# A change to a kernel

A Trainium2 kernel in raw Bass. Each change is traced through the code before it is run; then its result is given, and at the end why.

## The kernel

This version passes the check below. Parts that the changes do not touch are left out, as marked.

~~~python
from contextlib import ExitStack
import concourse.bass as bass
from concourse import mybir
F32 = mybir.dt.float32
F32R = mybir.dt.float32r
BF16 = mybir.dt.bfloat16
ALU = mybir.AluOpType
ACT = mybir.ActivationFunctionType
AX = mybir.AxisListType
P = 128
D = 512
T = 256
H = 16
DH = D // H
C = D // P
QT = T // P
BK = 512
KT = BK // P
HG = H // C
HP = 2 * HG
STEPS = HP * QT
ROWS = 3 * DH
# ... lines 23 to 28 stand in the diff
WEIGHT_STEPS = 7
FAR = 3.0e38
def need(engine, semaphore, value):
    if not isinstance(value, int) or value > 0:
# ... lines 33 to 39 stand in the diff
    LAST = HALVES + 2
    with ExitStack() as stack:
        def sem(name):
            return stack.enter_context(nc.semaphore(name))
# ... lines 44 to 46 left out
        def sb(name, shape, dtype, at=None):
            size = 1
            for n in shape[1:]:
                size *= n
            size = (size * (2 if dtype == BF16 else 4) + 31) // 32 * 32
            if at is None:
                at = place[0]
                place[0] += size
            return nc.alloc_sbuf_tensor_at(name, shape, dtype, offset=at)
        ident = sb("ident", [P, P], F32)
        small = sb("small", [P, 128], F32)
        o_acc_at = place[0]
# ... lines 59 to 83 left out
        weight_scales = sb("weight_scales", [P, 2 * IT], F32)
        probs_at = place[0]
        probs = sb("probs", [P, KT, 2, BK], F32)
        k_stack_at = place[0]
# ... lines 88 to 94 stand in the diff
        late = k_stack_at + 4 * H * BK
        wk_raw = sb("wk_raw", [P, C, D], F32, at=late)
        wv_raw = sb("wv_raw", [P, C, D], F32, at=late + 8192)
        wq_raw = sb("wq_raw", [P, C, D], F32, at=late + 16384)
        normed = sb("normed", [P, QT, D], F32, at=late + 24576)
        normed_t = sb("normed_t", [P, C, T], F32, at=late + 28672)
        spot = [wk_at]
        def over(name, shape, dtype=F32, at=None):
            size = 4 if dtype == F32 else 2
            for n in shape[1:]:
                size *= n
            if at is None:
                at = spot[0]
                spot[0] += size
# ... lines 109 to 115 stand in the diff
        cos_sb = over("cos_sb", [P, T])
        sin_sb = over("sin_sb", [P, T])
        mask_sb = over("mask_sb", [P, QT, T])
        ident_bf = over("ident_bf", [P, P], BF16)
# ... lines 120 to 131 stand in the diff
        masked = [over(f"masked{i}", [P, QT, T]) for i in range(2)]
        att = [over(f"att{i}", [P, QT, T]) for i in range(2)]
        att_t = [over(f"att_t{i}", [P, QT, T]) for i in range(2)]
# ... lines 135 to 155 stand in the diff
        ps_out = psum("ps_out")
        turn_banks = [ps_tile[:, i, :].bitcast(BF16) for i in range(2)]
# ... lines 158 to 163 left out
        w_lo_made = sem("w_lo_made")
        ctx_hi_made = sem("ctx_hi_made")
        ctx_lo_made = sem("ctx_lo_made")
# ... lines 167 to 169 left out
        q_projected = sem("q_projected")
# ... lines 171 to 174 left out
        zeroed = sem("zeroed")
        ones_made = sem("ones_made")
# ... lines 177 to 185 left out
        tile_summed = sem("tile_summed")
        unit_scored = sem("unit_scored")
# ... lines 188 to 203 left out
        chain = sem("chain")
        root_asked = sem("root_asked")
        root_taken = sem("root_taken")
        out_divided = sem("out_divided")
# ... lines 208 to 219 stand in the diff
        blocks_zeroed = sem("blocks_zeroed")
        blocks_turned = sem("blocks_turned")
        attended_projected = sem("attended_projected")
        x1_made = sem("x1_made")
        normed1_made = sem("normed1_made")
        normed1_turned = sem("normed1_turned")
        normed1_t_made = sem("normed1_t_made")
# ... lines 227 to 242 left out
        head_used = sem("head_used")
# ... lines 244 to 249 stand in the diff
        amax_made = sem("amax_made")
        down_quantised = sem("down_quantised")
# ... lines 252 to 268 stand in the diff
        def halves(engine, body):
# ... lines 270 to 279 left out
        def turn_groups():
            groups = []
            for turn in turns:
                last = groups[-1] if groups else []
                if last and len(last) < 8 and last[0][1] is turn[1] and last[0][3] == turn[3]:
                    last.append(turn)
                else:
# ... lines 287 to 293 stand in the diff
            _, dst, t, c = turn_groups()[n][0]
            return dst[:, c, P * t:P * (t + len(turn_groups()[n]))]
# ... lines 296 to 306 left out
        def in_range(h, first, last):
            return not isinstance(h, int) or first <= h <= last
# ... lines 309 to 311 left out
        def _(sync):
# ... lines 313 to 320 left out
            for r, part in enumerate((q_hi, q_lo, q_hi)):
                for j in range(HG):
                    sync.dma_start(q_stack[DH * r:DH * (r + 1), j::HG, :].bitcast(F32),
                                   part[DH * j:DH * (j + 1), :, :].bitcast(F32)).then_inc(q_stacked, 16)
# ... lines 325 to 329 left out
            def half(h, r, m):
# ... lines 331 to 336 stand in the diff
                    sync.dma_start(ctx_raw[:], ctx[nxt]).then_inc(ctx_landed, 16)
                eta = r % 2
                if in_range(h, 2, HALVES + 1):
                    done = h - 2
                    sync.wait_ge(stats_turned, done + 1)
                    sync.dma_start(turned_dram[:], stats_t[:]).then_inc(turned_stored, 16)
                    sync.wait_ge(turned_stored, 16 * (done + 1))
# ... lines 344 to 386 left out
            for i in range(4):
                for late in range(2):
                    sync.wait_ge(k_stacked[late][i], 3 * HG // 2 * 16 * ((HALVES - 1 - i) // 4 + 1))
            sync.dma_start(x1[:], x).then_inc(x_again, 16)
            sync.wait_ge(blocks_zeroed, 1)
            sync.dma_start(down_sb[0][:], wq_down).then_inc(attn_landed, 16)
            for k in range(2):
                rows = slice(L * k, L * (k + 1))
                for dst, w, first in ((0, wq_up_c, 0), (0, wq_up_e, DH // 2), (1, wk_up_c, 0),
# ... lines 396 to 418 stand in the diff
                nc.gpsimd.tensor_tensor(ctx_lo[parity][:, c, :], ctx_raw[:, c, :],
                                        ctx_hi[parity][:, c, :].bitcast(F32), ALU.subtract
# ... lines 421 to 426 stand in the diff
                        group = 2 * (h - 3) + a
# ... lines 428 to 430 left out
                        if isinstance(h, int) and h == 3 and a == 0:
                            pool.wait_ge(zeroed, 1)
# ... lines 433 to 443 left out
        def _(act):
            act.wait_ge(root_asked, 1)
            nc.scalar.activation(small[:, 4:6], small[:, 2:4], ACT.Sqrt).then_inc(root_taken, 1)
            def half(h, r, m):
# ... lines 448 to 450 left out
                for s in range(STEPS):
# ... lines 452 to 458 left out
                    if in_range(h, 1, HALVES):
# ... lines 460 to 464 left out
                        nc.scalar.activation(ps_tile[:, s % 2, :], ps_tile[:, s % 2, :], ACT.Exp,
                                             bias=block_neg_max[:, eta, s:s + 1],
                                             accum_out=block_sum[:, eta, s:s + 1]).then_inc(tile_summed, 1)
                    if s == 1 and in_range(h, 2, HALVES + 1):
# ... lines 469 to 471 left out
                        nc.scalar.activation(stats[:, 4:6, :], diffs[:], ACT.Exp).then_inc(diffs_exped, 1)
            halves(act, half)
# ... lines 474 to 488 stand in the diff
                if h < H:
                    for t in range(QT):
# ... lines 491 to 495 left out
                if h > 0:
                    act.wait_ge(head_turned, h)
                    need(act, head_used, h - 2)
# ... lines 499 to 509 stand in the diff
                nc.scalar.activation(silu[:, it, :], hidden_bank(it)[:, it % 2, 0:T], ACT.Silu,
                                     scale=small[:, 64 + it:65 + it]).then_inc(silu_made, 1)
        @block.vector
        def _(dve):
            steps = [0]
            def own(instruction):
                steps[0] += 1
                instruction.then_inc(chain, 1)
                dve.wait_ge(chain, steps[0])
            def split_high(blk, parity, c):
# ... lines 520 to 551 stand in the diff
                dve.wait_ge(landed, 16)
                nc.vector.tensor_copy(hi[:], raw[:]).then_inc(w_hi_made, 1)
                dve.wait_ge(w_hi_made, i + 1)
                nc.vector.tensor_tensor(lo[:], raw[:], hi[:].bitcast(F32), ALU.subtract
                                        ).then_inc(w_lo_made, 1)
# ... lines 557 to 562 left out
            dve.wait_ge(q_projected, 1)
# ... lines 564 to 567 left out
            nc.vector.tensor_copy(q_hi[:], q_nat[:]).then_inc(q_hi_made, 1)
# ... lines 569 to 583 stand in the diff
                own(nc.vector.tensor_scalar(scale, scale, 1.0 / QMAX, None, ALU.mult))
                own(nc.vector.reciprocal(small[:, 100:100 + tiles], scale))
# ... lines 586 to 616 left out
            def half(h, r, m):
# ... lines 618 to 620 left out
                for s in range(STEPS):
# ... lines 622 to 658 left out
                    if s == 6 and in_range(h, 2, HALVES + 1):
# ... lines 660 to 665 left out
                        dve.wait_ge(sums_scaled, 2 * (done + 1))
                        nc.vector.tensor_tensor(row_sum[:, eta, :], sum_parts[:, 0, :], sum_parts[:, 1, :],
                                                ALU.add).then_inc(sums_updated, 1)
                    if s == 8 and isinstance(h, int) and h == HALVES + 1:
                        dve.wait_ge(sums_updated, HALVES)
                        dve.wait_ge(turned_stored, 16 * HALVES)
# ... lines 672 to 682 stand in the diff
                        weight_step(m, 3 * (r - 1) + s - 14 + r)
                    if r % 2 == 1 and s in (1, 3, 7, 11) and in_range(h, 1, HALVES - 3):
                        split_high(2 * m + r // 2 + 1, (r // 2 + 1) % 2, (1, 3, 7, 11).index(s))
            def weight_step(m, k):
                largest, scale, inverse = small[:, 11:12], small[:, 12:13], small[:, 10:11]
# ... lines 688 to 708 left out
            add_out(2 * HALVES - 1, C - 1)
# ... lines 710 to 721 stand in the diff
                    own(nc.vector.tensor_scalar(turned[rows, e:e + DH // 2:2], w[rows, e + 1:e + DH // 2:2], -1.0,
# ... lines 723 to 733 stand in the diff
            for b in range(2):
                own(nc.vector.memset(att_t[b][:, 1, 0:P], 0.0))
            for i, scale in ((0, DH ** -0.5), (1, 1.0)):
# ... lines 737 to 741 left out
                for c in range(C):
                    last = nc.vector.scalar_tensor_tensor(rot_turned[:, c, :],
# ... lines 744 to 746 left out
                if i == 0:
                    for j in range(HG):
                        rows = slice(DH * j, DH * (j + 1))
                        last = nc.vector.tensor_tensor(q_masked[rows, j, :, :], rot_plain[rows, :, :],
# ... lines 751 to 755 left out
            for h in range(H + 1):
# ... lines 757 to 766 left out
                if h > 0:
# ... lines 768 to 772 left out
                    for t in range(QT):
                        nc.vector.tensor_scalar(att[b][:, t, 0:P * (t + 1)], att[b][:, t, 0:P * (t + 1)],
                                                head_stats(h - 1, 2, t), None, ALU.mult).then_inc(head_normed, 1)
# ... lines 776 to 817 stand in the diff
            pe.wait_ge(tokens_landed, 32)
# ... lines 819 to 834 left out
            def k_piece(h, r, m, s):
                a, i = s // 4, s % 4
                if s == 0:
                    pe.wait_ge(ctx_lo_made, C * (2 * m + r // 2 + 1))
                if i == 0:
                    need(pe, v_made, 2 * (h - 2) + a + 1)
                    if isinstance(h, int) and h == 0:
                        pe.wait_ge(w_lo_made, 1)
                        pe.wait_ge(q_scaled, 1)
                    elif isinstance(h, int) and h == 1:
                        pe.wait_ge(k_lo_made, 2 * (h - 1) + a + 1)
                chunk = 2 * (r % 2) + a
                for n in range(SPLIT[i], SPLIT[i + 1]):
                    c, w, z = order[n]
                    last = nc.tensor.matmul(ps_proj[:, a, :], (wk_hi, wk_lo)[w][:, c, P * chunk:P * (chunk + 1)],
                                            (ctx_hi, ctx_lo)[z][r // 2 % 2][:, c, :],
                                            start=(n == 0), stop=(n == len(order) - 1))
                if i == 3:
                    last.then_inc(k_projected, 1)
            def v_piece(h, r, m, s, k_before):
# ... lines 855 to 863 left out
                for n in range(SPLIT[i], SPLIT[i + 1]):
                    c, z, w = order[n]
                    last = nc.tensor.matmul(ps_proj[:, a, :],
                                            (ctx_hi, ctx_lo)[z][r // 2 % 2][:, c, P * tile:P * (tile + 1)],
                                            (wv_hi, wv_lo)[w][:, c, :],
# ... lines 869 to 876 stand in the diff
                        if s % STEPS in (0, 2 * QT):
                            pe.wait_ge(k_stacked[s // (2 * QT)][back], stacked_count(r, m, 1))
# ... lines 879 to 886 left out
                    if in_range(h, 3, LAST):
                        unit = STEPS * (h - 3) + s
                        back = (r - 3) % 4
                        if s == 0:
                            pe.wait_ge(rows_landed[(r - 3) % 2], 32 * (2 * m + (r - 3) // 2 + 1))
                            if isinstance(h, int) and h == 3:
                                pe.wait_ge(ones_made, 2)
                        need(pe, unit_exped, unit - 1)
                        a, kt, jp = s // 8, s % 8 // 2, s % 2
                        for j in range(2):
                            head = HP * (back % 2) + HG * a + 2 * jp + j
                            last = nc.tensor.matmul(ps_unit[:, s % 2, T * j:T * (j + 1)],
# ... lines 899 to 905 stand in the diff
                    if s % 4 == 3:
# ... lines 907 to 925 left out
                last.then_inc(pair_used, 1)
# ... lines 927 to 949 stand in the diff
                        last = nc.tensor.transpose(
                            ps_unit[:, c // 2, T * (c % 2) + P * t:T * (c % 2) + P * (t + 1)],
                            rows[:, t, P * c:P * (c + 1)], ident[:])
                last.then_inc(done, 1)
# ... lines 954 to 965 stand in the diff
                            last = nc.tensor.matmul(banks[:, lc // 2, T * (lc % 2):T * (lc % 2 + 1)],
# ... lines 967 to 1020 left out
            for t in range(QT):
# ... lines 1022 to 1035 stand in the diff
                    for c in range(C):
                        last = nc.tensor.matmul(hidden_bank(it)[:, it % 2, T * k:T * (k + 1)],
# ... lines 1038 to 1056 stand in the diff
    angle = (np.arange(T, dtype=np.float32)[:, None] * inv[None, :]).astype(np.float32)
    angle = np.concatenate((angle, angle), axis=1).T
    cos = np.concatenate((np.ones((DH // 2, T), np.float32), np.cos(angle)))
    sin = np.concatenate((np.zeros((DH // 2, T), np.float32), np.sin(angle)))
    return np.tile(cos, (HG, 1)).astype(np.float32), np.tile(sin, (HG, 1)).astype(np.float32)
def kernel(**inputs):
# ... lines 1063 to 1071 left out
    cos, sin = rope_tables()
# ... lines 1073 to 1088 left out
    aps = {n: nc.dram_tensor(f"in_{n}", v.shape, F32, kind="ExternalInput").ap() for n, v in arrays.items()}
    turned = nc.dram_tensor("turned_stats", (P, 6 * STEPS), F32, kind="Internal").ap()
# ... lines 1091 to 1099 stand in the diff
~~~

## The check

Each version is built for the chip and then run in the instruction-level simulator with its race detector on. The run must end, and the outputs must be finite and agree with the reference within bounds. A version can fail by a data race, a semaphore race, a deadlock, NaN or inf, wrong values, a read of memory that it has not written, or a refusal by the build. The simulator fills memory that was never written with NaN and refuses most reads of bytes that still belong to an earlier tile. The race detector takes semaphore waits and drains, with what follows from them, as order. Queue order serves between TensorE's matmuls and transposes, except in the row-tile case below; on another engine it does not order a compute instruction's write after an earlier compute instruction's read, whatever the distance. It also counts as data races, when nothing orders them, two engines on one PSUM bank and 32-partition quadrant, reads included; two matmuls from different row tiles of one tiling mode into one bank and quadrant; and two Pool instructions in which different Q7 cores both read or both write the same 16 partitions, the cores being counted from each operand's start partition. A wait on an engine's compute instruction covers its earlier compute instructions. Most reads of SBUF or PSUM bytes last written under another tensor's name are refused, padding included.

## Change 1, to the kernel above

~~~diff
--- before.py
+++ after.py
@@ -23,6 +23,7 @@
 L = 64
 I = 1408
 IT = I // P
+HIDDEN_PARTS = ((0, 3), (3, 7), (7, IT))
 QMAX = 127.0
 ROUND = 1.5 * 2 ** 23
 EPS = 1e-5
@@ -33,7 +34,7 @@
         engine.wait_ge(semaphore, value)
 def perceiver_layer(nc, x, ctx, wq, wk, wv, wo, wq_down, wk_down, wv_down, wq_up_c, wq_up_e, wk_up_c, wk_up_e,
                     wv_up, wc, clip_x, clip_down, w_gate_up, w_down, identity, cos, sin, mask, turned_dram,
-                    rows_dram, inverse_dram, integers_dram, out):
+                    rows_dram, inverse_dram, integers_dram, scales_dram, out):
     NB = ctx.shape[0]
     HALVES = 2 * NB
     ROUNDS = (2, (HALVES - 3) // 4)
@@ -88,7 +89,6 @@
         k_stack = [sb(f"k_stack{i}", [P, H, BK], F32R) for i in range(2)]
         assert place[0] <= nc.sbuf_usable_end, (place[0], nc.sbuf_usable_end)
         tokens = sb("tokens", [P, QT, D], F32, at=probs_at)
-        square = sb("square", [P, QT, D], F32, at=probs_at + 4096)
         q_nat = sb("q_nat", [P, C, T], F32, at=probs_at + 4096)
         q_hi = sb("q_hi", [P, C, T], F32R, at=probs_at + 8192)
         q_lo = sb("q_lo", [P, C, T], F32R, at=probs_at + 12288)
@@ -109,7 +109,10 @@
             return sb(name, shape, dtype, at=at)
         wo_sb = over("wo_sb", [P, C, D])
         down_at = spot[0]
-        down_sb = [over(f"down_sb{i}", [P, C, H * L]) for i in range(3)]
+        v_down_at = probs_at + 6 * C * I
+        down_sb = [over("down_sb0", [P, C, H * L]), over("down_sb1", [P, C, H * L]),
+                   over("down_sb2", [P, C, H * L], at=v_down_at)]
+        gate_t = over("gate_t", [P, C, I], BF16)
         wc_sb = over("wc_sb", [P, C, D])
         up_sb = [over(f"up_sb{i}", [P, 2 * DH]) for i in range(3)]
         turn_sb = [over(f"turn_sb{i}", [P, 2 * DH]) for i in range(2)]
@@ -120,12 +123,14 @@
         assert spot[0] <= k_hi_at
         spot[0] = k_hi_at
         x1 = over("x1", [P, QT, D])
-        square1 = over("square1", [P, QT, D])
-        rot_plain = over("rot_plain", [P, C, T], at=spot[0] - 4096)
+        rot_plain = over("rot_plain", [P, C, T])
         rot_turned = over("rot_turned", [P, C, T], at=spot[0])
         normed1 = over("normed1", [P, QT, D])
         normed1_t = over("normed1_t", [P, C, T])
+        silu = over("silu", [P, IT, T], at=spot[0])
+        hidden = over("hidden", [P, IT, T], at=spot[0] + 4 * IT * T)
         latent = [over(f"latent{i}", [P, H // 2, T]) for i in range(3)]
+        assert 8 * IT * T <= 12 * (H // 2) * T and spot[0] <= probs_at
         q_masked = over("q_masked", [P, HG, C, T], at=down_at)
         spot[0] = down_at + 16384
         y_t = over("y_t", [P, C, T])
@@ -135,21 +140,21 @@
         k_t = over("k_t", [P, C, T], at=o_acc_at)
         v_nat = over("v_nat", [P, QT, D], at=o_acc_at + 4096)
         spot[0] = probs_at
+        down_raw = over("down_raw", [P, C, I])
+        down_q = over("down_q", [P, C, I], BF16)
+        spot[0] = v_down_at + 4 * C * H * L
+        assert spot[0] >= k_stack_at + 4 * H * BK
         gate_q = over("gate_q", [P, IT, D], BF16)
         up_q = over("up_q", [P, IT, D], BF16)
-        down_raw = over("down_raw", [P, C, I])
-        down_q = over("down_q", [P, C, I], BF16)
-        gate_t = over("gate_t", [P, C, I], BF16)
-        up_t = over("up_t", [P, C, I], BF16)
+        down_scale_row = over("down_scale_row", [P, D])
         assert spot[0] <= nc.sbuf_usable_end
-        spot[0] = probs_at + 4 * IT * D
-        down_t = over("down_t", [P, IT, D], BF16)
-        spot[0] = down_at + 16384 + 4096
-        silu = over("silu", [P, IT, T])
-        hidden = over("hidden", [P, IT, T])
+        up_t = over("up_t", [P, C, I], BF16, at=spot[0] - 4 * D - 4 * IT * D)
+        down_t = over("down_t", [P, IT, D], BF16, at=spot[0] - 4 * D - 2 * IT * D)
+        spot[0] = v_down_at
         hidden_q = over("hidden_q", [P, IT, T], BF16)
         x_q = over("x_q", [P, C, T], BF16)
-        y2_t = over("y2_t", [P, C, T], at=o_acc_at)
+        x_rounded = over("x_rounded", [P, C, T])
+        y2 = over("y2", [P, QT, D], at=v_down_at + 2 * IT * T + 2 * C * T)
         ps_proj = psum("ps_proj")
         ps_tile = psum("ps_tile")
         ps_unit = psum("ps_unit")
@@ -208,12 +213,13 @@
         attended = sem("attended")
         wo_landed = sem("wo_landed")
         attn_landed = sem("attn_landed")
+        v_down_landed = sem("v_down_landed")
         x_again = sem("x_again")
         ffn_landed = sem("ffn_landed")
         weight_landed = sem("weight_landed")
         weight_steps = sem("weight_steps")
         weight_stored = sem("weight_stored")
-        integers_landed = sem("integers_landed")
+        integers_landed = [sem(f"integers_landed{i}") for i in range(2)]
         sums_inverted = sem("sums_inverted")
         inverse_stored = sem("inverse_stored")
         inverse_landed = sem("inverse_landed")
@@ -244,6 +250,10 @@
         y_made = sem("y_made")
         y_projected = sem("y_projected")
         x2_made = sem("x2_made")
+        gate_turned = sem("gate_turned")
+        gate_t_made = sem("gate_t_made")
+        down_scales_stored = sem("down_scales_stored")
+        down_scales_landed = sem("down_scales_landed")
         clip_asked = sem("clip_asked")
         clip_exped = sem("clip_exped")
         row_amax_made = sem("row_amax_made")
@@ -252,17 +262,16 @@
         ident_bf_made = sem("ident_bf_made")
         ffn_turned = sem("ffn_turned")
         ffn_t_made = sem("ffn_t_made")
-        x_quantised = sem("x_quantised")
         x_turned = sem("x_turned")
         x_q_made = sem("x_q_made")
         scales_made = sem("scales_made")
         ffn_up_projected = sem("ffn_up_projected")
         silu_made = sem("silu_made")
         hidden_made = sem("hidden_made")
+        hidden_maxed = sem("hidden_maxed")
+        normed2_made = sem("normed2_made")
         hidden_quantised = sem("hidden_quantised")
         ffn_down_projected = sem("ffn_down_projected")
-        y2_scaled = sem("y2_scaled")
-        y2_turned = sem("y2_turned")
         result_made = sem("result_made")
         result_stored = sem("result_stored")
         block = stack.enter_context(nc.Block())
@@ -287,7 +296,11 @@
                     groups.append([turn])
             return groups
         TURNS = len(turn_groups())
-        TURNS_EARLY = sum(group[0][0] is not down_q for group in turn_groups())
+        GATE_TURNS = sum(group[0][0] is gate_q for group in turn_groups())
+        EARLY_TURNS = 3 * GATE_TURNS // 2
+        def gate_turn(h, s):
+            n = STEPS * (h - HALVES - 1) + s - STEPS // 2 if isinstance(h, int) else -1
+            return n // 3 if n >= 0 and n % 3 == 0 and n // 3 < GATE_TURNS else None
         def turn_source(n):
             return turn_banks[n % 2][:, 0:P * len(turn_groups()[n])]
         def turn_target(n):
@@ -331,6 +344,12 @@
                 if r == 0 and weight_round(m):
                     need(sync, weight_steps, WEIGHT_STEPS * (m - 1))
                     sync.dma_start(weight_raw[:], w_gate_up[m - 1]).then_inc(weight_landed, 16)
+                if isinstance(h, int) and h == HALVES + 1:
+                    sync.wait_ge(unit_scored, STEPS * (HALVES - 2))
+                    sync.wait_ge(weight_stored, 16 * 2 * IT)
+                    for k, ints in enumerate((gate_q, up_q)):
+                        sync.dma_start(ints[:], integers_dram[IT * k:IT * (k + 1)].rearrange("t p d -> p t d")
+                                       ).then_inc(integers_landed[k], 16)
                 if r % 2 == 0 and in_range(h, 0, HALVES - 4):
                     nxt = 2 * m + r // 2 + 1
                     sync.wait_ge(ctx_lo_made, C * nxt)
@@ -396,23 +415,27 @@
                                       (1, wk_up_e, DH // 2), (2, wv_up, 0)):
                     sync.dma_start(up_sb[dst][rows, DH * k + first:DH * k + first + w.shape[1]], w
                                    ).then_inc(attn_landed, 16)
+            for dst, w in ((down_sb[1], wk_down), (cos_sb, cos), (sin_sb, sin), (mask_sb, mask), (wc_sb, wc)):
+                sync.dma_start(dst[:], w).then_inc(attn_landed, 16)
             sync.wait_ge(pair_used, 8 * HALVES)
-            sync.wait_ge(weight_stored, 16 * 2 * IT)
-            for k, ints in enumerate((gate_q, up_q)):
-                sync.dma_start(ints[:], integers_dram[IT * k:IT * (k + 1)].rearrange("t p d -> p t d")
-                               ).then_inc(integers_landed, 16)
-            for dst, w in ((down_sb[1], wk_down), (down_sb[2], wv_down), (wc_sb, wc), (cos_sb, cos), (sin_sb, sin),
-                           (mask_sb, mask)):
-                sync.dma_start(dst[:], w).then_inc(attn_landed, 16)
+            sync.dma_start(down_sb[2][:], wv_down).then_inc(v_down_landed, 16)
             sync.dma_start(down_raw[:], w_down).then_inc(ffn_landed, 16)
             for at, clip in enumerate((clip_x, clip_down)):
                 sync.dma_start(small[:, 16 + at:17 + at], clip.partition_broadcast(P)).then_inc(ffn_landed, 16)
+            sync.wait_ge(down_quantised, 1)
+            sync.dma_start(scales_dram.rearrange("c p -> p c"), small[:, 86:86 + C]).then_inc(down_scales_stored, 16)
+            sync.wait_ge(down_scales_stored, 16)
+            sync.dma_start(down_scale_row[:], scales_dram.rearrange("c p -> (c p)").partition_broadcast(P)
+                           ).then_inc(down_scales_landed, 16)
             sync.wait_ge(result_made, 1)
-            sync.dma_start(out, x1[:]).then_inc(result_stored, 16)
-            sync.wait_ge(result_stored, 16)
+            sync.dma_start(out[:, 0, :], x1[:, 0, :]).then_inc(result_stored, 16)
+            sync.wait_ge(result_made, 2)
+            sync.dma_start(out[:, 1, :], x1[:, 1, :]).then_inc(result_stored, 16)
+            sync.wait_ge(result_stored, 16 * QT)
         @block.gpsimd
         def _(pool):
             nc.gpsimd.memset(o_acc[:], 0.0).then_inc(zeroed, 1)
+            nc.gpsimd.memset(k_stack[0][ROWS:ROWS + 2, :, :].bitcast(F32), 1.0).then_inc(ones_made, 1)
             def split_low(blk, parity, c):
                 pool.wait_ge(ctx_hi_made, C * blk + c + 1)
                 need(pool, v_projected, KT * (blk - 1))
@@ -421,6 +444,9 @@
                                         ).then_inc(ctx_lo_made, 1)
             for c in range(C):
                 split_low(0, 0, c)
+            pool.wait_ge(w_lo_made, 2)
+            pool.wait_ge(q_projected, 1)
+            nc.gpsimd.memset(k_stack[1][ROWS:ROWS + 2, :, :].bitcast(F32), 1.0).then_inc(ones_made, 1)
             def half(h, r, m):
                 for a in range(2):
                     if in_range(h, 3, LAST):
@@ -474,15 +500,19 @@
             def move_turns(first, last):
                 for n in range(first, last):
                     act.wait_ge(ffn_turned, n + 1)
-                    nc.scalar.copy(turn_target(n), turn_source(n)).then_inc(ffn_t_made, 1)
-            move_turns(0, TURNS_EARLY)
+                    nc.scalar.copy(turn_target(GATE_TURNS + n), turn_source(GATE_TURNS + n)
+                                   ).then_inc(ffn_t_made, 1)
+            move_turns(0, 1)
             act.wait_ge(root_asked, 2)
             nc.scalar.activation(small[:, 4:6], small[:, 2:4], ACT.Sqrt).then_inc(root_taken, 1)
+            move_turns(1, EARLY_TURNS - GATE_TURNS)
             for i in range(3):
                 for j, bank in enumerate(latent_banks(i)):
                     act.wait_ge(latent_projected, 2 * i + j + 1)
                     nc.scalar.copy(latent[i][:, 4 * j:4 * j + 4, :].rearrange("p c t -> p (c t)"),
                                    bank[:].rearrange("p b n -> p (b n)")).then_inc(latent_made, 1)
+            act.wait_ge(clip_asked, 1)
+            nc.scalar.activation(small[:, 18:20], small[:, 16:18], ACT.Exp, scale=-1.0).then_inc(clip_exped, 1)
             act.wait_ge(v_up_projected, 1)
             nc.scalar.copy(v_nat[:], ps_out[:]).then_inc(v_nat_made, 1)
             for h in range(H + 1):
@@ -499,11 +529,10 @@
                     b = (h - 1) % 2
                     nc.scalar.copy(att_t[b][:, 0, :], ps_unit[:, b, 0:T]).then_inc(head_t_made, 1)
                     nc.scalar.copy(att_t[b][:, 1, P:T], ps_unit[:, b, T:T + P]).then_inc(head_t_made, 1)
-            move_turns(TURNS_EARLY, TURNS)
+            move_turns(EARLY_TURNS - GATE_TURNS, EARLY_TURNS - GATE_TURNS + 3)
             act.wait_ge(root_asked, 3)
             nc.scalar.activation(small[:, 4:6], small[:, 2:4], ACT.Sqrt).then_inc(root_taken, 1)
-            act.wait_ge(clip_asked, 1)
-            nc.scalar.activation(small[:, 18:20], small[:, 16:18], ACT.Exp, scale=-1.0).then_inc(clip_exped, 1)
+            move_turns(EARLY_TURNS - GATE_TURNS + 3, TURNS - GATE_TURNS)
             act.wait_ge(scales_made, 1)
             for it in range(IT):
                 act.wait_ge(ffn_up_projected, it + 1)
@@ -520,32 +549,37 @@
                 dve.wait_ge(ctx_landed, 16 * (blk + 1))
                 need(dve, v_projected, KT * (blk - 1))
                 nc.vector.tensor_copy(ctx_hi[parity][:, c, :], ctx_raw[:, c, :]).then_inc(ctx_hi_made, 1)
-            def layer_norm(source, scratch, result, count):
-                mean, variance, root = small[:, 0:2], small[:, 2:4], small[:, 4:6]
-                own(nc.vector.tensor_reduce(mean, source[:], AX.X, ALU.add))
-                own(nc.vector.tensor_scalar(mean, mean, 1.0 / D, None, ALU.mult))
+            def own_all(instructions):
+                for instruction in instructions:
+                    steps[0] += 1
+                    instruction.then_inc(chain, 1)
+                dve.wait_ge(chain, steps[0])
+            def layer_norm(source, result, count, add=None):
+                variance, root, new = small[:, 2:4], small[:, 4:6], small[:, 6:8]
+                parts, moments = small[:, 110:122], small[:, 122:126]
                 for t in range(QT):
-                    own(nc.vector.tensor_scalar(result[:, t, :], source[:, t, :], small[:, t:t + 1], None,
-                                                ALU.subtract))
-                own(nc.vector.tensor_tensor(scratch[:], result[:], result[:], ALU.mult))
-                own(nc.vector.tensor_reduce(variance, scratch[:], AX.X, ALU.add))
-                nc.vector.tensor_scalar(variance, variance, 1.0 / D, EPS, ALU.mult, ALU.add
-                                        ).then_inc(root_asked, 1)
+                    if add is not None:
+                        add(t)
+                    nc.vector.bn_stats(parts[:, 6 * t:6 * (t + 1)], source[:, t, :]).then_inc(chain, 1)
+                    steps[0] += 1
+                dve.wait_ge(chain, steps[0])
+                own_all([nc.vector.bn_aggr(moments[:, 2 * t:2 * (t + 1)], parts[:, 6 * t:6 * (t + 1)])
+                         for t in range(QT)])
+                nc.vector.tensor_scalar(variance, moments[:, 1:4:2], EPS, None, ALU.add).then_inc(root_asked, 1)
                 dve.wait_ge(root_taken, count)
-                own(nc.vector.reciprocal(small[:, 6:8], root))
-                own(nc.vector.tensor_tensor(small[:, 6:8], small[:, 6:8], variance, ALU.mult))
-                own(nc.vector.tensor_tensor(small[:, 6:8], small[:, 6:8], root, ALU.add))
-                own(nc.vector.tensor_scalar(small[:, 6:8], small[:, 6:8], 0.5, None, ALU.mult))
-                own(nc.vector.reciprocal(small[:, 8:10], small[:, 6:8]))
-                for t in range(QT):
-                    own(nc.vector.tensor_scalar(result[:, t, :], result[:, t, :], small[:, 8 + t:9 + t],
-                                                None, ALU.mult))
+                own(nc.vector.reciprocal(new, root))
+                own(nc.vector.tensor_tensor(new, new, variance, ALU.mult))
+                own(nc.vector.tensor_tensor(new, new, root, ALU.add))
+                own(nc.vector.tensor_scalar(new, new, 0.5, None, ALU.mult))
+                own(nc.vector.reciprocal(small[:, 8:10], new))
+                own_all([nc.vector.tensor_scalar(result[:, t, :], source[:, t, :], moments[:, 2 * t:2 * t + 1],
+                                                 small[:, 8 + t:9 + t], ALU.subtract, ALU.mult)
+                         for t in range(QT)])
             own(nc.vector.memset(neg_max[:], FAR))
             own(nc.vector.memset(row_sum[:], 0.0))
             own(nc.vector.memset(stats[:], 0.0))
-            nc.vector.memset(k_stack[0][ROWS:ROWS + 2, :, :].bitcast(F32), 1.0).then_inc(ones_made, 1)
             dve.wait_ge(tokens_landed, 32)
-            layer_norm(tokens, square, normed, 1)
+            layer_norm(tokens, normed, 1)
             nc.vector.engine_nop().then_inc(normed_made, 1)
             for raw, landed, hi, lo, i in ((wk_raw, wk_landed, wk_hi, wk_lo, 0),
                                            (wv_raw, wv_landed, wv_hi, wv_lo, 1)):
@@ -569,15 +603,13 @@
             dve.wait_ge(q_hi_made, 1)
             nc.vector.tensor_tensor(q_lo[:], q_nat[:], q_hi[:].bitcast(F32), ALU.subtract
                                     ).then_inc(q_lo_made, 1)
-            dve.wait_ge(w_lo_made, 2)
-            nc.vector.memset(k_stack[1][ROWS:ROWS + 2, :, :].bitcast(F32), 1.0).then_inc(ones_made, 1)
             def move_y(chunk):
                 dve.wait_ge(head_used, HG * (chunk + 1))
                 nc.vector.tensor_copy(y_t[:, chunk, :], ps_out[:, chunk % 2, 0:T]).then_inc(y_made, 1)
-            def to_integers(result, values, inverse):
-                own(nc.vector.tensor_scalar(values, values, inverse, QMAX, ALU.mult, ALU.min))
-                own(nc.vector.tensor_scalar(values, values, -QMAX - 1.0, ROUND, ALU.max, ALU.add))
-                own(nc.vector.tensor_scalar(result, values, ROUND, None, ALU.subtract))
+            def to_integers(result, scratch, values, inverse):
+                own(nc.vector.tensor_scalar(scratch, values, inverse, QMAX, ALU.mult, ALU.min))
+                own(nc.vector.tensor_scalar(scratch, scratch, -QMAX - 1.0, ROUND, ALU.max, ALU.add))
+                own(nc.vector.tensor_scalar(result, scratch, ROUND, None, ALU.subtract))
             def quantise_rows(raw, result, tiles, at, done):
                 scale = small[:, at:at + tiles]
                 own(nc.vector.tensor_reduce(scale, raw[:], AX.X, ALU.max, apply_absolute_value=True))
@@ -672,11 +704,15 @@
                         own(nc.vector.reciprocal(stats[:, 0:2, :], row_sum[:]))
                         nc.vector.transpose(stats_t[:, 0:32], stats[:, 0:2, :].rearrange("p k n -> p (k n)")
                                             ).then_inc(sums_inverted, 1)
+                    if s == 2 and isinstance(h, int) and h == HALVES + 1:
                         dve.wait_ge(v_projected, 2 * HALVES)
-                        for w in up_sb + turn_sb:
-                            own(nc.vector.memset(w[:], 0.0))
+                        own_all([nc.vector.memset(w[:], 0.0) for w in up_sb + turn_sb])
+                        nc.vector.engine_nop().then_inc(blocks_zeroed, 1)
                         nc.vector.tensor_copy(ident_bf[:], ident[:]).then_inc(ident_bf_made, 1)
-                        nc.vector.engine_nop().then_inc(blocks_zeroed, 1)
+                    n = gate_turn(h, s - 1)
+                    if n is not None:
+                        dve.wait_ge(gate_turned, n + 1)
+                        nc.vector.tensor_copy(turn_target(n), turn_source(n)).then_inc(gate_t_made, 1)
                     if s == 12 and in_range(h, 3, LAST):
                         add_out(2 * (h - 3), 2 * ((r - 1) % 2))
                     if r in (1, 2) and s >= 14 - r and weight_round(m):
@@ -710,12 +746,18 @@
             dve.wait_ge(inverse_landed, 16 * C)
             dve.wait_ge(out_added, 2 * HALVES)
             nc.vector.tensor_tensor(o_acc[:], o_acc[:], alpha_cols[:], ALU.mult).then_inc(out_divided, 1)
-            dve.wait_ge(attended_projected, 1)
+            def residual(projected):
+                def add(t):
+                    dve.wait_ge(projected, t + 1)
+                    own(nc.vector.tensor_tensor(x1[:, t, :], x1[:, t, :], ps_proj[:, t, :], ALU.add))
+                return add
             dve.wait_ge(x_again, 16)
-            own(nc.vector.tensor_tensor(x1[:], x1[:], ps_proj[:], ALU.add))
-            layer_norm(x1, square1, normed1, 2)
+            layer_norm(x1, normed1, 2, residual(attended_projected))
             nc.vector.engine_nop().then_inc(normed1_made, 1)
-            dve.wait_ge(attn_landed, 16 * 17)
+            dve.wait_ge(normed1_turned, 1)
+            nc.vector.tensor_copy(normed1_t[:].rearrange("p c t -> p (c t)"),
+                                  ps_unit[:].rearrange("p b n -> p (b n)")).then_inc(normed1_t_made, 1)
+            dve.wait_ge(attn_landed, 16 * 16)
             for w, turned in zip(up_sb, turn_sb):
                 for k in range(2):
                     rows, e = slice(L * k, L * (k + 1)), DH * k + DH // 2
@@ -723,11 +765,12 @@
                                                 None, ALU.mult))
                     own(nc.vector.tensor_copy(turned[rows, e + 1:e + DH // 2:2], w[rows, e:e + DH // 2:2]))
             nc.vector.engine_nop().then_inc(blocks_turned, 1)
-            dve.wait_ge(normed1_turned, 1)
-            nc.vector.tensor_copy(normed1_t[:].rearrange("p c t -> p (c t)"),
-                                  ps_unit[:].rearrange("p b n -> p (b n)")).then_inc(normed1_t_made, 1)
             dve.wait_ge(ffn_landed, 16 * 3)
             quantise_rows(down_raw, down_q, C, 86, down_quantised)
+            nc.vector.engine_nop().then_inc(clip_asked, 1)
+            dve.wait_ge(clip_exped, 1)
+            own(nc.vector.tensor_scalar(small[:, 18:20], small[:, 18:20], 1.0, None, ALU.add))
+            own(nc.vector.reciprocal(small[:, 18:20], small[:, 18:20]))
             dve.wait_ge(latent_projected, 2)
             own(nc.vector.memset(q_masked[:], 0.0))
             dve.wait_ge(latent_projected, 4)
@@ -776,42 +819,40 @@
                 if h % HG == 2 and h > HG:
                     move_y(h // HG - 1)
             move_y(C - 1)
-            dve.wait_ge(y_projected, 1)
-            own(nc.vector.tensor_tensor(x1[:], x1[:], ps_proj[:], ALU.add))
-            layer_norm(x1, square1, normed1, 3)
+            layer_norm(x1, normed1, 3, residual(y_projected))
+            nc.vector.engine_nop().then_inc(normed2_made, 1)
             nc.vector.tensor_reduce(small[:, 20:21], normed1[:], AX.XY, ALU.max, apply_absolute_value=True
                                     ).then_inc(row_amax_made, 1)
-            nc.vector.engine_nop().then_inc(clip_asked, 1)
-            dve.wait_ge(clip_exped, 1)
-            own(nc.vector.tensor_scalar(small[:, 18:20], small[:, 18:20], 1.0, None, ALU.add))
-            own(nc.vector.reciprocal(small[:, 18:20], small[:, 18:20]))
             scale_of(0)
-            own(nc.vector.tensor_scalar(small[:, 64:64 + 2 * IT], weight_scales[:], small[:, 24:25], None, ALU.mult))
-            nc.vector.engine_nop().then_inc(scales_made, 1)
-            to_integers(normed1[:], normed1[:], small[:, 26:27])
-            nc.vector.engine_nop().then_inc(x_quantised, 1)
+            nc.vector.tensor_scalar(small[:, 64:64 + 2 * IT], weight_scales[:], small[:, 24:25], None, ALU.mult
+                                    ).then_inc(scales_made, 1)
+            dve.wait_ge(scales_made, 1)
             dve.wait_ge(x_turned, 1)
-            nc.vector.tensor_copy(x_q[:].rearrange("p c t -> p (c t)"), ps_unit[:].rearrange("p b n -> p (b n)")
-                                  ).then_inc(x_q_made, 1)
+            to_integers(x_q[:].rearrange("p c t -> p (c t)"), x_rounded[:].rearrange("p c t -> p (c t)"),
+                        ps_unit[:].rearrange("p b n -> p (b n)"), small[:, 26:27])
+            nc.vector.engine_nop().then_inc(x_q_made, 1)
             for it in range(IT):
                 dve.wait_ge(silu_made, it + 1)
                 nc.vector.scalar_tensor_tensor(hidden[:, it, :], hidden_bank(it)[:, it % 2, T:2 * T],
                                                small[:, 75 + it:76 + it], silu[:, it, :], ALU.mult, ALU.mult
                                                ).then_inc(hidden_made, 1)
-            dve.wait_ge(hidden_made, IT)
-            nc.vector.tensor_reduce(small[:, 21:22], hidden[:], AX.XY, ALU.max, apply_absolute_value=True
-                                    ).then_inc(row_amax_made, 1)
+                dve.wait_ge(hidden_made, it + 1)
+                last = nc.vector.tensor_reduce(small[:, 94 + it:95 + it], hidden[:, it, :], AX.X, ALU.max,
+                                               apply_absolute_value=True)
+                last.then_inc(hidden_maxed, 1)
+            dve.wait_ge(hidden_maxed, IT)
+            nc.vector.tensor_reduce(small[:, 21:22], small[:, 94:94 + IT], AX.X, ALU.max).then_inc(row_amax_made, 1)
             scale_of(1)
-            own(nc.vector.tensor_scalar(small[:, 86:86 + C], small[:, 86:86 + C], small[:, 25:26], None, ALU.mult))
-            to_integers(hidden_q[:], hidden[:], small[:, 27:28])
-            nc.vector.engine_nop().then_inc(hidden_quantised, 1)
-            dve.wait_ge(ffn_down_projected, 1)
-            for c in range(C):
-                last = nc.vector.tensor_scalar(y2_t[:, c, :], ps_out[:, c // 2, T * (c % 2):T * (c % 2 + 1)],
-                                               small[:, 86 + c:87 + c], None, ALU.mult)
-            last.then_inc(y2_scaled, 1)
-            dve.wait_ge(y2_turned, 1)
-            nc.vector.tensor_tensor(x1[:], x1[:], ps_proj[:], ALU.add).then_inc(result_made, 1)
+            for first, last in HIDDEN_PARTS:
+                to_integers(hidden_q[:, first:last, :], hidden[:, first:last, :], hidden[:, first:last, :],
+                            small[:, 27:28])
+                nc.vector.engine_nop().then_inc(hidden_quantised, 1)
+            dve.wait_ge(down_scales_landed, 16)
+            for t in range(QT):
+                dve.wait_ge(ffn_down_projected, t + 1)
+                own(nc.vector.scalar_tensor_tensor(y2[:, t, :], ps_out[:, t, :], small[:, 25:26], down_scale_row[:],
+                                                   ALU.mult, ALU.mult))
+                nc.vector.tensor_tensor(x1[:, t, :], x1[:, t, :], y2[:, t, :], ALU.add).then_inc(result_made, 1)
         @block.tensor
         def _(pe):
             pe.wait_ge(normed_made, 1)
@@ -869,8 +910,24 @@
                                             start=(n == 0), stop=(n == len(order) - 1))
                 if i == 3:
                     last.then_inc(v_projected, 1)
+            def turn_group(n, done):
+                for k, (src, _, t, c) in enumerate(turn_groups()[n]):
+                    last = nc.tensor.transpose(turn_banks[n % 2][:, P * k:P * (k + 1)],
+                                               src[:, t, P * c:P * (c + 1)], ident_bf[:])
+                last.then_inc(done, 1)
             def half(h, r, m):
+                if isinstance(h, int) and h == 1:
+                    for s in range(STEPS // 2):
+                        k_piece(h, r, m, s)
                 for s in range(STEPS):
+                    n = gate_turn(h, s)
+                    if n is not None:
+                        if n == 0:
+                            pe.wait_ge(ident_bf_made, 1)
+                            pe.wait_ge(integers_landed[0], 16)
+                            pe.wait_ge(tile_summed, STEPS * HALVES)
+                        need(pe, gate_t_made, n - 1)
+                        turn_group(n, gate_turned)
                     if in_range(h, 1, HALVES):
                         tile = STEPS * (h - 1) + s
                         back = (r - 1) % 4
@@ -899,7 +956,7 @@
                                                     k_stack[back // 2][0:ROWS + 2, head, P * kt:P * (kt + 1)],
                                                     q_stack[0:ROWS + 2, head, :], start=True, stop=True)
                         last.then_inc(unit_scored, 1)
-                    if s < 8 and in_range(h, 0, HALVES - 1):
+                    if s < 8 and in_range(h, 0, HALVES - 1) and not (isinstance(h, int) and h == 1):
                         k_piece(h, r, m, s)
                     if s >= 8 and in_range(h, 1, HALVES):
                         v_piece(h - 1, (r - 1) % 4, m + (r - 1) // 4, s - 8, in_range(h, 1, HALVES - 1))
@@ -927,23 +984,19 @@
             halves(pe, half)
             output(LAST + 1, (LAST + 1) % 4, (LAST + 1) // 4, -1)
             def turn_weights(first, last):
-                for n in range(first, last):
+                for n in range(first - GATE_TURNS, last - GATE_TURNS):
                     need(pe, ffn_t_made, n - 1)
-                    for k, (src, _, t, c) in enumerate(turn_groups()[n]):
-                        turn = nc.tensor.transpose(turn_banks[n % 2][:, P * k:P * (k + 1)],
-                                                   src[:, t, P * c:P * (c + 1)], ident_bf[:])
-                    turn.then_inc(ffn_turned, 1)
+                    turn_group(n + GATE_TURNS, ffn_turned)
             pe.wait_ge(out_divided, 1)
             pe.wait_ge(wo_landed, 16)
             for t in range(QT):
                 for c in range(C):
                     last = nc.tensor.matmul(ps_proj[:, t, :], o_acc[:, c, P * t:P * (t + 1)], wo_sb[:, c, :],
                                             start=(c == 0), stop=(c == C - 1))
-            last.then_inc(attended_projected, 1)
-            pe.wait_ge(ident_bf_made, 1)
-            pe.wait_ge(integers_landed, 16 * 2)
-            pe.wait_ge(tile_summed, STEPS * HALVES)
-            turn_weights(0, TURNS_EARLY)
+                last.then_inc(attended_projected, 1)
+            pe.wait_ge(integers_landed[1], 16)
+            pe.wait_ge(gate_t_made, GATE_TURNS)
+            turn_weights(GATE_TURNS, EARLY_TURNS)
             def turn_rows(rows, done):
                 for c in range(C):
                     for t in range(QT):
@@ -954,12 +1007,13 @@
             pe.wait_ge(normed1_made, 1)
             turn_rows(normed1, normed1_turned)
             pe.wait_ge(normed1_t_made, 1)
-            pe.wait_ge(attn_landed, 16 * 17)
-            pe.wait_ge(ffn_t_made, TURNS_EARLY)
+            pe.wait_ge(attn_landed, 16 * 16)
+            pe.wait_ge(ffn_t_made, EARLY_TURNS - GATE_TURNS)
             for i in range(3):
                 for b, banks in enumerate(latent_banks(i)):
                     if i == 2:
                         pe.wait_ge(latent_made, b + 1)
+                        pe.wait_ge(v_down_landed, 16)
                     for lc in range(4):
                         for c in range(C):
                             at = P * (4 * b + lc)
@@ -1022,14 +1076,15 @@
                 for c in range(C):
                     last = nc.tensor.matmul(ps_proj[:, t, :], y_t[:, c, P * t:P * (t + 1)], wc_sb[:, c, :],
                                             start=(c == 0), stop=(c == C - 1))
-            last.then_inc(y_projected, 1)
+                last.then_inc(y_projected, 1)
             pe.wait_ge(down_quantised, 1)
             pe.wait_ge(head_masked, H)
-            turn_weights(TURNS_EARLY, TURNS)
-            pe.wait_ge(x_quantised, 1)
+            turn_weights(EARLY_TURNS, TURNS - 3)
+            pe.wait_ge(normed2_made, 1)
             turn_rows(normed1, x_turned)
+            turn_weights(TURNS - 3, TURNS)
             pe.wait_ge(x_q_made, 1)
-            pe.wait_ge(ffn_t_made, TURNS)
+            pe.wait_ge(ffn_t_made, TURNS - GATE_TURNS)
             for it in range(IT):
                 need(pe, hidden_made, it - 3)
                 for k, w in enumerate((gate_t, up_t)):
@@ -1038,19 +1093,14 @@
                                                 w[:, c, P * it:P * (it + 1)], x_q[:, c, :],
                                                 start=(c == 0), stop=(c == C - 1))
                 last.then_inc(ffn_up_projected, 1)
-            pe.wait_ge(hidden_quantised, 1)
-            for c in range(C):
-                for it in range(IT):
-                    last = nc.tensor.matmul(ps_out[:, c // 2, T * (c % 2):T * (c % 2 + 1)],
-                                            down_t[:, it, P * c:P * (c + 1)], hidden_q[:, it, :],
-                                            start=(it == 0), stop=(it == IT - 1))
-            last.then_inc(ffn_down_projected, 1)
-            pe.wait_ge(y2_scaled, 1)
-            for t in range(QT):
-                for c in range(C):
-                    last = nc.tensor.transpose(ps_proj[:, t, P * c:P * (c + 1)], y2_t[:, c, P * t:P * (t + 1)],
-                                               ident[:])
-            last.then_inc(y2_turned, 1)
+            for part, (first, end) in enumerate(HIDDEN_PARTS):
+                pe.wait_ge(hidden_quantised, part + 1)
+                for t in range(QT):
+                    for it in range(first, end):
+                        last = nc.tensor.matmul(ps_out[:, t, :], hidden_q[:, it, P * t:P * (t + 1)], down_t[:, it, :],
+                                                start=(it == 0), stop=(it == IT - 1))
+                    if end == IT:
+                        last.then_inc(ffn_down_projected, 1)
 def rope_tables():
     import numpy as np
     inv = (1.0 / np.float32(10000.0) ** (np.arange(0, DH // 2, 2, dtype=np.float32) / np.float32(DH // 2))).astype(np.float32)
@@ -1091,9 +1141,11 @@
     rows = nc.dram_tensor("rows", (H, T), F32, kind="Internal").ap()
     inverse = nc.dram_tensor("inverse_sums", (H, T), F32, kind="Internal").ap()
     integers = nc.dram_tensor("integer_weights", (2 * IT, P, D), BF16, kind="Internal").ap()
+    scales = nc.dram_tensor("down_scales", (C, P), F32, kind="Internal").ap()
     out = nc.dram_tensor("out_0", (P, QT, D), F32, kind="ExternalOutput").ap()
     perceiver_layer(nc, **aps, turned_dram=turned, rows_dram=rows,
-                    inverse_dram=inverse, integers_dram=integers, out=out)
+                    inverse_dram=inverse, integers_dram=integers, scales_dram=scales,
+                    out=out)
     result = run_bass_kernel_spmd(nc, [{f"in_{n}": v for n, v in arrays.items()}], core_ids=[0])
     got = result.results[0]["out_0"].reshape(P, QT, D)
     return np.ascontiguousarray(got.transpose(1, 0, 2)).reshape(1, T, D)
~~~

### Trace

1. The diff in order.
 - Adds `HIDDEN_PARTS` and `scales_dram`; drops `square` and `square1`.
 - Re-lays `down_sb[2]`, `gate_t`, `silu`/`hidden`, `gate_q`/`up_q`, `up_t`/`down_t`, `x_rounded`, `y2`.
 - New semaphores: `v_down_landed`, a pair of `integers_landed`, `gate_turned`, `gate_t_made`, `down_scales_*`, `hidden_maxed`, `normed2_made`.
 - `gate_turn` places gate transposes in the late halves; banks `ps_tile`.
 - sync: loads `gate_q`/`up_q` in half HALVES+1; 16 loads on `attn_landed`; scales go out to DRAM and back as a row; the result leaves in two parts.
 - Pool: two memsets of `k_stack[i][ROWS:ROWS + 2]` move here from Vector.
 - ACT: split `move_turns`, earlier `clip_exped`.
 - Vector: `bn_stats` layer norm, `own_all`, zeroing at s == 2, gate copies, clip earlier, chunked integers, new residual.
 - PE: `turn_group`, early K pieces of half 1, per-t increments, down projection in parts with token rows as output.

2. Space. With C=4, I=1408: `down_raw` is 22528 bytes and `down_q` 11264, so `v_down_at` = probs_at+33792, exactly past them. `down_sb[2]` takes 16384, ending at probs_at+50176. `k_stack_at + 4*H*BK` is probs_at+16384+32768 = probs_at+49152, so the assert holds. `gate_q` is 50176..61440, `up_q` 61440..72704, `down_scale_row` ends at 74752. `k_stack[1]` ends at 81920. `up_t` lands at 50176 over `gate_q`, `down_t` at 61440 over `up_q`. All fit.

3. Is `gate_q` loaded while `k_stack[1]` is still read? sync waits `unit_scored, STEPS * (HALVES - 2)`, so halves 0..HALVES-3 are scored. The last block uses `k_stack[(NB-1) % 2]`. For odd NB that is `k_stack[0]` and the load is safe; for even NB it would be a race. NB comes from inputs not printed. The assert keeping the integers past `k_stack[0]` fits odd NB. Not decided here.

4. Gate turns. Eleven tiles per c group as 8+3, so `GATE_TURNS` = 8 and `EARLY_TURNS` = 12. In half HALVES+1, s=8 gives n=0, s=11 gives 1, s=14 gives 2; in HALVES+2, s=1 gives 3, and the last, 7, is at s=13. Vector uses s-1, so it copies n=7 at s=14. Its s=0 in HALVES+2 gives 7, not a multiple of 3, so nothing is lost. PE waits `ident_bf_made`, `integers_landed[0]` and `tile_summed, STEPS * HALVES`, and `gate_t_made, n - 1` guards each bank's reuse. Closed.

5. `up_t` over `gate_q`: PE waits `gate_t_made, GATE_TURNS` before the up turns, and ACT writes only after `ffn_turned`. `down_t` over `up_q`: the up groups precede the down groups on PE, and ACT waits `ffn_turned, n + 1`. Closed.

6. `attn_landed`: `down_sb[0]` 1, then 2 passes of 5 loads = 10, then 5 more: 16. Both waits say `16 * 16`. `wv_down` counts on `v_down_landed`, which PE awaits at i == 2. Closed.

7. Layer norm. `bn_stats` fills 6 columns per t at 110:122 and `bn_aggr` fills 122:126; `moments[:, 1:4:2]` is the two variances. The chain is awaited between them. `own_all` waits on the last count. Row length is 512. Columns 94:105 for `hidden_maxed` overlap old reciprocals at 100:104, long finished through `own`. Closed.

8. FFN tail. `hidden_q` 5632 bytes, `x_q` 2048, `x_rounded` 4096, `y2` over `x_rounded`: 11776 bytes in the freed 16384. `y2` is written after `x_rounded` was consumed through `own`, and is read under its own name. `ps_out[:, t, :]` opens one group per bank, with start at it=0 and stop at it=10 over parts 0-3, 3-7, 7-11. `hidden_quantised` reaches 3. Closed.

9. Early K pieces for h=1: the `need` on `v_made` has values 2*(-1)+a+1 = -1 and 0, so it is skipped as before; `k_lo_made` values 1 and 2 come from half 0. V pieces follow at s>=8. No new cycle shows.

10. Pool memsets. Bytes first: `k_stack[0]` rows 96:98 overlap none of the early tensors, which lie in `probs` or from `late` on. The second memset overlaps the raw weights and normed tensors; it waits `w_lo_made, 2` and `q_projected, 1`. PE waits `ones_made, 2`. As bytes, ordered.

11. Now the Q7 cores. The Pool queue begins:
`nc.gpsimd.memset(o_acc[:], 0.0).then_inc(zeroed, 1)`
`nc.gpsimd.memset(k_stack[0][ROWS:ROWS + 2, :, :].bitcast(F32), 1.0).then_inc(ones_made, 1)`.
ROWS = 3*32 = 96. `o_acc` is used as `o_acc[:, c, P * t:...]` against `wo_sb` on all 128 partitions, so its memset starts at 0 and core 6 writes partitions 96-111. The second memset starts at 96; with cores counted from the start partition, core 0 writes 96, 97 in that same group of 16. Two different cores both write one 16-partition group.

12. Does anything order the two? No Pool wait lies between them; `zeroed` is waited on only in half 3. The Trainium skill's GPSIMD page says consecutive Pool instructions are no barrier between cores: a core that finishes its share starts the next instruction while others still write. Core 0 can therefore enter the second memset while core 6 is still on `o_acc`. Is a shared byte required? The check names "both read or both write the same 16 partitions", and two reads of one byte could never be a byte race, so the rule concerns the partitions. It applies.

13. The following instructions repeat it. `split_low(0, 0, c)` waits only on `ctx_hi_made` (and a skipped `need`), then writes `ctx_lo` from partition 0; its core 6 writes 96-111, with no Pool-side wait on `ones_made`. The memset of `k_stack[1]` comes after four such writes. Its waits are `w_lo_made` from Vector and `q_projected` from PE, neither shown to follow `ctx_lo_made`. In the earlier version these memsets were Vector instructions, where no such core split exists.

14. Ranking. The Pool pair stands at the very start of the queue, adjacent and without a wait on every schedule; it is met first. The `gate_q` load of step 3 is only possible, depending on NB, and is also a race. No deadlock, space or value fault was found. The forecast is a data race between the Pool memset of `o_acc` and the memset at partition 96.

Verdict before the run: it fails with a data race (chance of passing: 21 in 100).

### Result

The version was refused by the build.

~~~text
ValueError: Your last dimension for down_scales ap.ap=[[1, 128], [128, 4]] isn't contiguous! This results in O(n) DMAs for 1 element each. Fix or silence with `dma_start(..., allow_slow_non_contiguous=True)` or `with nc.allow_non_contiguous_dma(reason=...)`, which add [1, 1] padding
  line 1146, in kernel: perceiver_layer(nc, **aps, turned_dram=turned, rows_dram=rows,
  line 324, in perceiver_layer: @block.sync
  line 426, in _: sync.dma_start(scales_dram.rearrange("c p -> p c"), small[:, 86:86 + C]).then_inc(down_scales_stored, 16)
~~~

## Why change 1 failed

Another version passed the same check. Against the failing version:

~~~diff
--- before.py
+++ after.py
@@ -423,7 +423,8 @@
             for at, clip in enumerate((clip_x, clip_down)):
                 sync.dma_start(small[:, 16 + at:17 + at], clip.partition_broadcast(P)).then_inc(ffn_landed, 16)
             sync.wait_ge(down_quantised, 1)
-            sync.dma_start(scales_dram.rearrange("c p -> p c"), small[:, 86:86 + C]).then_inc(down_scales_stored, 16)
+            sync.dma_start(scales_dram.rearrange("c p -> p c"), small[:, 86:86 + C],
+                           allow_slow_non_contiguous=True).then_inc(down_scales_stored, 16)
             sync.wait_ge(down_scales_stored, 16)
             sync.dma_start(down_scale_row[:], scales_dram.rearrange("c p -> (c p)").partition_broadcast(P)
                            ).then_inc(down_scales_landed, 16)
@@ -435,6 +436,7 @@
         @block.gpsimd
         def _(pool):
             nc.gpsimd.memset(o_acc[:], 0.0).then_inc(zeroed, 1)
+            pool.wait_ge(zeroed, 1)
             nc.gpsimd.memset(k_stack[0][ROWS:ROWS + 2, :, :].bitcast(F32), 1.0).then_inc(ones_made, 1)
             def split_low(blk, parity, c):
                 pool.wait_ge(ctx_hi_made, C * blk + c + 1)
@@ -442,11 +444,14 @@
                 nc.gpsimd.tensor_tensor(ctx_lo[parity][:, c, :], ctx_raw[:, c, :],
                                         ctx_hi[parity][:, c, :].bitcast(F32), ALU.subtract
                                         ).then_inc(ctx_lo_made, 1)
+            pool.wait_ge(ones_made, 1)
             for c in range(C):
                 split_low(0, 0, c)
             pool.wait_ge(w_lo_made, 2)
             pool.wait_ge(q_projected, 1)
+            pool.wait_ge(ctx_lo_made, C)
             nc.gpsimd.memset(k_stack[1][ROWS:ROWS + 2, :, :].bitcast(F32), 1.0).then_inc(ones_made, 1)
+            pool.wait_ge(ones_made, 2)
             def half(h, r, m):
                 for a in range(2):
                     if in_range(h, 3, LAST):
~~~

The build stops at `sync.dma_start(scales_dram.rearrange("c p -> p c"), small[:, 86:86 + C])`. `scales_dram` is the DRAM tensor `down_scales` of shape `(C, P)` = (4, 128), so its rows are 128 elements long. The rearranged view walks p first with step 1 and c last with step 128, which is the message's `ap.ap=[[1, 128], [128, 4]]`. The last dimension therefore steps 128 elements, and each float32 becomes a transfer of its own: 128 × 4 = 512 single elements. In raw Bass, as here, the builder refuses such a pattern unless the call carries `allow_slow_non_contiguous=True` or stands under `nc.allow_non_contiguous_dma`. That rule comes from the message; the Trainium skill's DMA page gives the cost behind it, one descriptor per element for a strided last dimension.

The repair's first hunk adds the flag. It silences a cost check: by the message it adds only a [1, 1] padding to the pattern, so the elements named and their addresses stay as they were.

The other two hunks answer a different matter, the Pool order. They add `pool.wait_ge(zeroed, 1)`, `pool.wait_ge(ones_made, 1)`, `pool.wait_ge(ctx_lo_made, C)` and `pool.wait_ge(ones_made, 2)` around the two memsets that start at partition 96. The refused version never reached the simulator, so that race was not run.

On a chip. The build refuses this version, so no program exists and nothing reaches a chip.

The trace in hindsight. Step 1 lists "scales go out to DRAM and back as a row", but no later step takes up that store. Step 8 covers the tail without it, and step 14 states that nothing but races was found. The legality of the new operand was assumed. Two printed lines show it: `scales = nc.dram_tensor("down_scales", (C, P), F32, kind="Internal").ap()` and `scales_dram.rearrange("c p -> p c")`, which leave a last dimension of step P = 128 with count 4. Whether the builder refuses or only warns is told by the message alone; the DMA page gives only the cost.

Steps 11 to 13 name a second fault, the Pool memsets whose different cores write partitions 96-111. The passing version adds waits at exactly those places, so the finding likely holds, but it would be met only after a build. Step 14 wrongly ranked it first.

Step 3 left the `gate_q` load open for even NB. The passing version keeps that load, and the simulator raised nothing there for the NB used.

To carry over. When a change adds a DMA through a transposing `rearrange` of a DRAM tensor, write out its [step, count] pairs and check that the last step is 1 or that the call carries the builder's flag. Do this before ranking any race, since a refusal by the build is met first.
